# Earlier weight prefetch and key stacking on the DMA queue, weight rescaling moved from ScalarE to GpSimd, and first layer-norm variance and root batched over all eight rows

A Trainium2 kernel in raw Bass, reviewed for correctness before it was run.

## The reference

~~~python
import numpy as np
import jax
import jax.numpy as jnp
def _softmax(x, axis=-1):
    return jax.nn.softmax(x, axis=axis)
def _gelu(x):
    return jax.nn.gelu(x, approximate=True)
def _silu(x):
    return jax.nn.silu(x)
def _sigmoid(x):
    return jax.nn.sigmoid(x)
def _layernorm(x, axis=-1, eps=1e-05):
    m = jnp.mean(x, axis=axis, keepdims=True)
    v = jnp.var(x, axis=axis, keepdims=True)
    return (x - m) / jnp.sqrt(v + eps)
def _scatter_add(tgt, idx, src, axis=0):
    return tgt.at[idx].add(src)
def _segment_sum(src, seg, n):
    return jax.ops.segment_sum(src, seg, n)
kernel_name = 'mk_xattn_ffn_d2_seqx_r2_599342'
def setup_inputs(seed: int=0):
    np.random.seed(seed)
    _w = jnp.asarray
    def _rec_inputs():
        import jax
        import jax.numpy as jnp
        _rk = jax.random.key(seed)
        x = -0.0002928 + 1 * jax.random.normal(jax.random.fold_in(_rk, 1), (8, 100, 512), jnp.float32)
        _lenS = 100 - jax.random.randint(jax.random.fold_in(_rk, 7), (8,), 0, max(1, 100 // 4) + 1, jnp.int32)
        _lenS2 = 722 - jax.random.randint(jax.random.fold_in(_rk, 8), (8,), 0, max(1, 722 // 4) + 1, jnp.int32)
        _ctx_1024P = jax.random.normal(jax.random.fold_in(_rk, 11), (8, 16, 512), jnp.float32)
        _ctx_1024c = jax.random.dirichlet(jax.random.fold_in(_rk, 511), 0.3 * jnp.ones((16,), jnp.float32), (8, 722))
        _ctx_1024t = jnp.einsum('bsk,bkd->bsd', _ctx_1024c, _ctx_1024P)
        _ctx_1024t = _ctx_1024t * jax.lax.rsqrt(jnp.mean(jnp.square(_ctx_1024t)) + 1e-12) * 0.953939
        ctx_1024 = 2.81802e-05 + 1.00001 * (_ctx_1024t + 0.3 * jax.random.normal(jax.random.fold_in(_rk, 611), (8, 722, 512), jnp.float32))
        return (x, ctx_1024)
    x, ctx_1024 = _rec_inputs()
    def _L0_xattn_setup():
        import jax, jax.numpy as jnp
        import numpy as np
        D_MODEL = 512
        N_HEADS = 16
        HEAD_DIM = D_MODEL // N_HEADS
        key = jax.random.key(seed)
        k1, k2, k3, k4, k5, k6 = jax.random.split(key, 6)
        B, T_q, T_kv = (4, 512, 2048)
        s = 1.0 / np.sqrt(D_MODEL)
        return {'query': jax.random.normal(k1, (B, T_q, D_MODEL), dtype=jnp.float32), 'kv_source': jax.random.normal(k2, (B, T_kv, D_MODEL), dtype=jnp.float32), 'w_q': jax.random.normal(k3, (D_MODEL, D_MODEL), dtype=jnp.float32) * s, 'w_k': jax.random.normal(k4, (D_MODEL, D_MODEL), dtype=jnp.float32) * s, 'w_v': jax.random.normal(k5, (D_MODEL, D_MODEL), dtype=jnp.float32) * s, 'w_o': jax.random.normal(k6, (D_MODEL, D_MODEL), dtype=jnp.float32) * s}
    _L0_xattn_all = _L0_xattn_setup()
    _L0_xattn_in = {k: v for k, v in _L0_xattn_all.items() if k in ('w_q', 'w_k', 'w_v', 'w_o')}
    del _L0_xattn_all
    def _L0_ffn_setup():
        import jax, jax.numpy as jnp
        import numpy as np
        DIM = 512
        NUM_EXPERTS = 8
        ACTIVE_EXPERTS = 2
        EXPERT_DIM = 1024
        key = jax.random.key(seed)
        k1, k2, k3, k4 = jax.random.split(key, 4)
        x = jax.random.normal(k1, (1, 1024, DIM), dtype=jnp.float32)
        gate_w = jax.random.normal(k2, (NUM_EXPERTS, DIM), dtype=jnp.float32) * 0.02
        balance_bias = jnp.zeros((NUM_EXPERTS,), dtype=jnp.float32)
        w1 = jax.random.normal(k3, (NUM_EXPERTS, EXPERT_DIM, DIM), dtype=jnp.float32) * 0.02
        w2 = jax.random.normal(k4, (NUM_EXPERTS, DIM, EXPERT_DIM), dtype=jnp.float32) * 0.02
        return {'x': x, 'gate_w': gate_w, 'balance_bias': balance_bias, 'w1': w1, 'w2': w2}
    _L0_ffn_all = _L0_ffn_setup()
    _L0_ffn_in = {k: v for k, v in _L0_ffn_all.items() if k in ('gate_w', 'balance_bias', 'w1', 'w2')}
    del _L0_ffn_all
    def _L1_xattn_setup():
        import jax, jax.numpy as jnp
        import numpy as np
        D_MODEL = 512
        NUM_HEADS = 16
        D_K = D_MODEL // NUM_HEADS
        key = jax.random.key(seed)
        ks = jax.random.split(key, 11)
        B, L = (4, 1024)
        s = 0.02
        return {'query': jax.random.normal(ks[0], (B, L, D_MODEL), jnp.float32), 'key': jax.random.normal(ks[1], (B, L, D_MODEL), jnp.float32), 'value': jax.random.normal(ks[2], (B, L, D_MODEL), jnp.float32), 'Wq': jax.random.normal(ks[3], (D_MODEL, D_MODEL), jnp.float32) * s, 'bq': jnp.zeros((D_MODEL,), jnp.float32), 'Wk': jax.random.normal(ks[4], (D_MODEL, D_MODEL), jnp.float32) * s, 'bk': jnp.zeros((D_MODEL,), jnp.float32), 'Wv': jax.random.normal(ks[5], (D_MODEL, D_MODEL), jnp.float32) * s, 'bv': jnp.zeros((D_MODEL,), jnp.float32), 'Wo': jax.random.normal(ks[6], (D_MODEL, D_MODEL), jnp.float32) * s, 'bo': jnp.zeros((D_MODEL,), jnp.float32)}
    _L1_xattn_all = _L1_xattn_setup()
    _L1_xattn_in = {k: v for k, v in _L1_xattn_all.items() if k in ('Wq', 'bq', 'Wk', 'bk', 'Wv', 'bv', 'Wo', 'bo')}
    del _L1_xattn_all
    def _L1_ffn_setup():
        import jax, jax.numpy as jnp
        import numpy as np
        B, T, D, E, H = (8, 1024, 512, 8, 128)
        LN_EPS = 1e-05
        key = jax.random.key(seed)
        ks = jax.random.split(key, 4)
        return {'x': jax.random.normal(ks[0], (B, T, D), dtype=jnp.float32), 'Wg': jax.random.normal(ks[1], (E, D), dtype=jnp.float32) * 0.02, 'ln_scale': jnp.ones((E, D), dtype=jnp.float32), 'ln_bias': jnp.zeros((E, D), dtype=jnp.float32), 'W1': jax.random.normal(ks[2], (E, D, H), dtype=jnp.float32) * 0.02, 'b1': jnp.zeros((E, H), dtype=jnp.float32), 'W2': jax.random.normal(ks[3], (E, H, D), dtype=jnp.float32) * 0.02, 'b2': jnp.zeros((E, D), dtype=jnp.float32)}
    _L1_ffn_all = _L1_ffn_setup()
    _L1_ffn_in = {k: v for k, v in _L1_ffn_all.items() if k in ('Wg', 'ln_scale', 'ln_bias', 'W1', 'b1', 'W2', 'b2')}
    del _L1_ffn_all
    return {'x': x, 'ctx_1024': ctx_1024, 'L0_xattn_w_q': _L0_xattn_in['w_q'], 'L0_xattn_w_k': _L0_xattn_in['w_k'], 'L0_xattn_w_v': _L0_xattn_in['w_v'], 'L0_xattn_w_o': _L0_xattn_in['w_o'], 'L0_ffn_gate_w': _L0_ffn_in['gate_w'], 'L0_ffn_balance_bias': _L0_ffn_in['balance_bias'], 'L0_ffn_w1': _L0_ffn_in['w1'], 'L0_ffn_w2': _L0_ffn_in['w2'], 'L1_xattn_Wq': _L1_xattn_in['Wq'], 'L1_xattn_bq': _L1_xattn_in['bq'], 'L1_xattn_Wk': _L1_xattn_in['Wk'], 'L1_xattn_bk': _L1_xattn_in['bk'], 'L1_xattn_Wv': _L1_xattn_in['Wv'], 'L1_xattn_bv': _L1_xattn_in['bv'], 'L1_xattn_Wo': _L1_xattn_in['Wo'], 'L1_xattn_bo': _L1_xattn_in['bo'], 'L1_ffn_Wg': _L1_ffn_in['Wg'], 'L1_ffn_ln_scale': _L1_ffn_in['ln_scale'], 'L1_ffn_ln_bias': _L1_ffn_in['ln_bias'], 'L1_ffn_W1': _L1_ffn_in['W1'], 'L1_ffn_b1': _L1_ffn_in['b1'], 'L1_ffn_W2': _L1_ffn_in['W2'], 'L1_ffn_b2': _L1_ffn_in['b2']}
def reference(x, ctx_1024, L0_xattn_w_q, L0_xattn_w_k, L0_xattn_w_v, L0_xattn_w_o, L0_ffn_gate_w, L0_ffn_balance_bias, L0_ffn_w1, L0_ffn_w2, L1_xattn_Wq, L1_xattn_bq, L1_xattn_Wk, L1_xattn_bk, L1_xattn_Wv, L1_xattn_bv, L1_xattn_Wo, L1_xattn_bo, L1_ffn_Wg, L1_ffn_ln_scale, L1_ffn_ln_bias, L1_ffn_W1, L1_ffn_b1, L1_ffn_W2, L1_ffn_b2):
    import jax
    import jax.numpy as jnp
    def _L0_xattn_ref(query, kv_source, w_q, w_k, w_v, w_o):
        import jax, jax.numpy as jnp
        import numpy as np
        D_MODEL = 512
        N_HEADS = 16
        HEAD_DIM = D_MODEL // N_HEADS
        B, T_q, _ = query.shape
        T_kv = kv_source.shape[1]
        q = (query @ w_q.T).reshape(B, T_q, N_HEADS, HEAD_DIM)
        k = (kv_source @ w_k.T).reshape(B, T_kv, N_HEADS, HEAD_DIM)
        v = (kv_source @ w_v.T).reshape(B, T_kv, N_HEADS, HEAD_DIM)
        scale = HEAD_DIM ** (-0.5)
        attn = jax.nn.softmax(jnp.einsum('bqhd,bkhd->bhqk', q, k) * scale, axis=-1)
        out = jnp.einsum('bhqk,bkhd->bqhd', attn, v).reshape(B, T_q, D_MODEL)
        return out @ w_o.T
    def _L0_ffn_ref(x, gate_w, balance_bias, w1, w2):
        import jax, jax.numpy as jnp
        import numpy as np
        DIM = 512
        NUM_EXPERTS = 8
        ACTIVE_EXPERTS = 2
        EXPERT_DIM = 1024
        B, S, D = x.shape
        T = B * S
        xf = x.reshape(T, D)
        gate_logits = jnp.einsum('td,ed->te', xf, gate_w)
        gate_scores = jax.nn.sigmoid(gate_logits + balance_bias)
        topk_scores, topk_idx = jax.lax.top_k(gate_scores, ACTIVE_EXPERTS)
        topk_scores = topk_scores / (topk_scores.sum(axis=-1, keepdims=True) + 1e-06)
        comb = jnp.zeros((T, NUM_EXPERTS), dtype=x.dtype)
        comb = comb.at[jnp.arange(T)[:, None], topk_idx].add(topk_scores)
        h = jax.nn.silu(jnp.einsum('td,ehd->teh', xf, w1))
        expert_out = jnp.einsum('teh,edh->ted', h, w2)
        out = jnp.einsum('te,ted->td', comb, expert_out)
        return out.reshape(B, S, D)
    def _L1_xattn_ref(query, key, value, Wq, bq, Wk, bk, Wv, bv, Wo, bo):
        import jax, jax.numpy as jnp
        import numpy as np
        D_MODEL = 512
        NUM_HEADS = 16
        D_K = D_MODEL // NUM_HEADS
        B, Lq, _ = query.shape
        Lk = key.shape[1]
        q = (query @ Wq.T + bq).reshape(B, Lq, NUM_HEADS, D_K).transpose(0, 2, 1, 3)
        k = (key @ Wk.T + bk).reshape(B, Lk, NUM_HEADS, D_K).transpose(0, 2, 1, 3)
        v = (value @ Wv.T + bv).reshape(B, Lk, NUM_HEADS, D_K).transpose(0, 2, 1, 3)
        scores = jnp.einsum('bhqd,bhkd->bhqk', q, k) / jnp.sqrt(jnp.float32(D_K))
        attn = jax.nn.softmax(scores, axis=-1)
        out = jnp.einsum('bhqk,bhkd->bhqd', attn, v)
        out = out.transpose(0, 2, 1, 3).reshape(B, Lq, D_MODEL)
        return out @ Wo.T + bo
    def _L1_ffn_ref(x, Wg, ln_scale, ln_bias, W1, b1, W2, b2):
        import jax, jax.numpy as jnp
        import numpy as np
        B, T, D, E, H = (8, 1024, 512, 8, 128)
        LN_EPS = 1e-05
        Bs, Ts, Ds = x.shape
        xt = x.reshape(Bs * Ts, Ds)
        logits = xt @ Wg.T
        top1 = jnp.argmax(logits, axis=-1)
        mu = jnp.mean(xt, axis=-1, keepdims=True)
        var = jnp.mean(jnp.square(xt - mu), axis=-1, keepdims=True)
        xhat = (xt - mu) * jax.lax.rsqrt(var + LN_EPS)
        n_experts = Wg.shape[0]
        def body(y, p):
            s_e, b_e, w1, bb1, w2, bb2, eid = p
            h = jax.nn.gelu((xhat * s_e + b_e) @ w1 + bb1, approximate=False)
            out = h @ w2 + bb2
            mask = (top1 == eid)[:, None].astype(out.dtype)
            return (y + mask * out, None)
        y0 = jnp.zeros_like(xt)
        y, _ = jax.lax.scan(body, y0, (ln_scale, ln_bias, W1, b1, W2, b2, jnp.arange(n_experts)))
        return y.reshape(Bs, Ts, Ds)
    x = x + _L0_xattn_ref(_layernorm(x, axis=-1), ctx_1024, L0_xattn_w_q, L0_xattn_w_k, L0_xattn_w_v, L0_xattn_w_o)
    x = x + _L0_ffn_ref(_layernorm(x, axis=-1), L0_ffn_gate_w, L0_ffn_balance_bias, L0_ffn_w1, L0_ffn_w2)
    x = x + _L1_xattn_ref(_layernorm(x, axis=-1), ctx_1024, ctx_1024, L1_xattn_Wq, L1_xattn_bq, L1_xattn_Wk, L1_xattn_bk, L1_xattn_Wv, L1_xattn_bv, L1_xattn_Wo, L1_xattn_bo)
    x = x + _L1_ffn_ref(_layernorm(x, axis=-1), L1_ffn_Wg, L1_ffn_ln_scale, L1_ffn_ln_bias, L1_ffn_W1, L1_ffn_b1, L1_ffn_W2, L1_ffn_b2)
    return x
_drawn_inputs = setup_inputs
def setup_inputs(seed=0):
    import zlib
    import numpy as np
    out = dict(_drawn_inputs(seed))
    spreads = {'L0_ffn_balance_bias': (0.0, 0.1),
     'L1_xattn_bq': (0.0, 0.8),
     'L1_xattn_bk': (0.0, 0.8),
     'L1_xattn_bv': (0.0, 0.1),
     'L1_xattn_bo': (0.0, 0.1),
     'L1_ffn_ln_scale': (1.0, 0.6),
     'L1_ffn_ln_bias': (0.0, 0.8),
     'L1_ffn_b1': (0.0, 0.682),
     'L1_ffn_b2': (0.0, 0.1)}
    factors = {'L1_xattn_Wq': 6.306, 'L1_xattn_Wk': 6.229}
    for name, (base, spread) in spreads.items():
        noise = np.random.default_rng([zlib.crc32(name.encode()), seed]).standard_normal(out[name].shape)
        drawn = base * np.exp(spread * noise) if base else spread * noise
        out[name] = jnp.asarray(drawn.astype(out[name].dtype))
    for name, factor in factors.items():
        out[name] = (out[name] * factor).astype(out[name].dtype)
    return out
~~~

## The kernel before

This version passed the check below.

Parts that the change does not touch are left out, as marked.

~~~python
from contextlib import ExitStack
import concourse.bass as bass
import numpy as np
from concourse import mybir
NB, TQ, D = 8, 100, 512
NT = NB * TQ
NK = 722
NH, DH = 16, 32
NE = 8
HID0 = 1024
HID1 = 128
P = 128
C = D // P
HALF_K = NK // 2
HALF_T = NT // 2
KT_TILES = -(-NK // P)
LAST_K = NK - (KT_TILES - 1) * P
HT = HID0 // P
W_SCALE = 256.0
UNSCALE = 1.0 / W_SCALE
Q_UNSCALE = UNSCALE / float(np.sqrt(DH))
LN_EPS = 1e-5
def key_rows(t):
    return LAST_K if t == KT_TILES - 1 else P
UNITS = [("V", 0), ("K", 0, 0), ("K", 0, 1), ("V", 1), ("K", 1, 0), ("V", 2), ("K", 1, 1),
         ("K", 2, 0), ("V", 3), ("K", 2, 1), ("V", 4), ("K", 3, 0), ("V", 5), ("K", 3, 1)]
NU = len(UNITS)
STEPS = NH + 2
K_UNIT = {(u[1], u[2]): n for n, u in enumerate(UNITS) if u[0] == "K"}
PAIR_LAST = [K_UNIT[(1, 1)], K_UNIT[(3, 1)]]
# ... lines 31 to 40 left out
PASSES_AT = pass_steps()
ENDS_AT = [[u for u, c, k in step if (c, k) == (C - 1, 2)] for step in PASSES_AT]
# ... lines 43 to 45 left out
def build(nc, a):
    fp32, fp16, u32 = mybir.dt.float32, mybir.dt.float16, mybir.dt.uint32
    ALU = mybir.AluOpType
    ACT = mybir.ActivationFunctionType
    AX = mybir.AxisListType
    ctx = ExitStack()
    with ctx:
        def sb(name, shape, dt=fp32):
            return ctx.enter_context(nc.sbuf_tensor(name, shape, dt))
        def sem(name):
            return ctx.enter_context(nc.semaphore(name))
# ... lines 57 to 61 left out
        QT = xTf[:, :, :].rearrange("p c t -> p (c t)").bitcast(fp16).rearrange(
            "p (s c t) -> p s c t", s=2, c=C)
        W = sb("W", [P, 4, 2, C, D], fp16)
# ... lines 65 to 85 left out
        AREA = 28144
# ... lines 87 to 94 left out
        KT = part(C * NK, fp16).rearrange("p (s g n) -> p s g n", s=2, g=C)
        kst_at = at[0]
        Kst = part(NH * NK // 2, fp16).rearrange("p (h n) -> p h n", h=NH)
        V = [part(KT_TILES * NH * DH, fp16).rearrange("p (t h s d) -> p t h s d", t=KT_TILES, h=NH, s=2)
# ... lines 99 to 103 left out
        PT = [part(KT_TILES * P, fp16).rearrange("p (s t q) -> p s t q", s=2, t=KT_TILES) for _ in range(2)]
# ... lines 105 to 140 left out
        psum = ctx.enter_context(nc.psum_tensor("psum", [P, 8, 512], fp32))
        S_BANK, T_BANK, O_BANK, J_BANK = 0, 2, 4, 6
        hidden_bias = psum[:, O_BANK, NB * NE:NB * NE + NE]
        LOGITS_OUT = (15, 20)
        SPREAD_BANKS = (O_BANK + 1, J_BANK + 1)
# ... lines 146 to 173 left out
        OT_AT = {2 * k: k for k in range(NB - 1)}
        PROD_AT = {2 * k + 2 + i: (k, i) for k in range(NB - 1) for i in range(2)}
        ADD_AT = {2 * k + 4: k for k in range(NB - 1)}
        MOMENTS_AT = {2 * k + 5: k for k in range(NB - 1)}
        APPLY_AT = {2 * k + 6: k for k in range(6)}
        LNT_AT = {2 * k + 7: k for k in range(6)}
        def weight_chunks_at(s, layer, b):
            if b == NB - 2 and 4 <= s < 8:
                return [(layer, 3, s - 4)]
# ... lines 183 to 186 left out
            return []
        def expert_chunks_at(s, layer, b):
            if layer == 0 and b == NB - 1 and 12 <= s < 16:
                return [s - 12]
# ... lines 191 to 195 left out
        W_ORDER = ((0, 1, 2, 3), (2, 0, 1, 3))
        def w_count(layer, k, c):
            return 16 * layer + 4 * W_ORDER[layer].index(k) + c + 1
        def head(gb, par, h):
# ... lines 200 to 202 left out
        def _(sp):
            def load_weights(layer, k):
                sp.dma_start(Wf[layer][k], a[("wk", "wv", "wq", "wo")[k] + str(layer)]).then_inc(w_in[k], 16)
            def apart():
                sp.wait_ge(x_in, 16)
# ... lines 208 to 210 left out
            def stack_q(b, par):
                for r in range(3):
                    for j in range(4):
                        src = QT[32 * j:32 * j + 32, r // 2, :, bass.ds(b * TQ, TQ)]
                        sp.dma_start(Qst[par][32 * r:32 * r + 32, j:NH:4, :], src).then_inc(qst_in[par], 16)
            def stack_k(gb, pair):
                sp.wait_ge(proj_lo, gb * NU + PAIR_LAST[pair] + 1)
                for r in range(3):
                    for j in range(4):
                        sp.dma_start(Kst[32 * r:32 * r + 32, 8 * pair + j:8 * pair + 8:4, :],
                                     KT[32 * j:32 * j + 32, r % 2, 2 * pair:2 * pair + 2, :])\
                            .then_inc(kst_in[pair], 16)
            sp.dma_start(ctxF[:, :, :], a["ctx"][0]).then_inc(ctx_in, 16)
            load_weights(0, 0)
# ... lines 225 to 235 left out
            sp.dma_start(bal[0:TQ, 0, :], a["bal"].partition_broadcast(TQ)).then_inc(small_in, 16)
            sp.dma_start(bvB[0:TQ, :], a["bv"].partition_broadcast(TQ)).then_inc(small_in, 16)
            sp.dma_start(lnsT[:, :, :], a["lns"]).then_inc(small_in, 16)
            sp.dma_start(lnbT[:, :, :], a["lnb"]).then_inc(small_in, 16)
            sp.dma_start(b1T[:, :], a["b1"]).then_inc(small_in, 16)
            for layer in range(2):
                g0 = layer * NB
                if layer == 1:
                    sp.wait_ge(fw_split, 2 * NE)
                    load_ctx(0)
                sp.wait_ge(ctx_split, g0 + 1)
                load_ctx(1)
                if layer == 1:
                    sp.wait_ge(y_ps, 2 * C * NE)
                    sp.dma_start(boB[0:TQ, :], a["bo"].partition_broadcast(TQ)).then_inc(bo_in, 16)
                sp.wait_ge(q_lo, 8 * layer + 8)
                stack_q(0, 0)
                stack_k(g0, 0)
                stack_k(g0, 1)
                def next_stacks(b, gb, par):
                    stack_q(b + 1, 1 - par)
                    for pair in range(2):
                        stack_k(gb + 1, pair)
                with sp.Fori(0, 3) as i:
                    for par in range(2):
                        b, gb = 2 * i + par, g0 + 2 * i + par
                        sp.wait_ge(ctx_split, gb + 2)
                        apart()
                        load_ctx(b + 2)
                        next_stacks(b, gb, par)
                sp.wait_ge(ctx_split, g0 + NB)
                load_weights(layer, 3)
                if layer == 0:
                    sp.wait_ge(proj_ps, (NB - 1) * NU)
                    load_weights(1, 2)
                next_stacks(NB - 2, g0 + NB - 2, 0)
                sp.wait_ge(proj_ps, (g0 + NB) * NU)
                sp.wait_ge(w_split, w_count(layer, 3, 3))
                if layer == 0:
                    load_weights(1, 0)
                    load_weights(1, 1)
                    sp.wait_ge(w_split, w_count(1, 0, 3))
                    sp.dma_start(wf, a["w1_0"][0]).then_inc(wf_in, 16)
                    sp.wait_ge(fw_split, 1)
                    sp.dma_start(wf, a["w2_0"][0]).then_inc(wf_in, 16)
                    with sp.Fori(1, NE) as e:
                        sp.wait_ge(fw_split, 2 * e)
                        apart()
                        sp.dma_start(wf, a["w1_0"][bass.ds(e, 1), :, :].rearrange("o p n -> p (o n)"))\
                            .then_inc(wf_in, 16)
                        sp.wait_ge(fw_split, 2 * e + 1)
                        apart()
                        sp.dma_start(wf, a["w2_0"][bass.ds(e, 1), :, :].rearrange("o p n -> p (o n)"))\
                            .then_inc(wf_in, 16)
                else:
                    sp.dma_start(wf, a["w1_1"]).then_inc(wf_in, 16)
                    sp.dma_start(b2f[0:NE, :], a["b2"]).then_inc(b2_in, 16)
                    sp.wait_ge(fw_split, 2 * NE + 1)
                    sp.wait_ge(bh_ps, 1)
                    sp.dma_start(wf, a["w2_1"]).then_inc(wf_in, 16)
            for b in range(NB):
                sp.wait_ge(x_new, NB + b + 1)
                sp.dma_start(a["out"][:, b, :], x[0:TQ, b, :]).then_inc(out_written, 16)
            sp.wait_ge(out_written, 16 * NB)
        @block.gpsimd
        def _(pool):
            def split_ctx(gb, par):
                pool.wait_ge(ctx_in, 16 * (gb + 1))
                pool.sem_inc(ctx_begun, 1)
                nc.gpsimd.tensor_copy(ctxH[par][:, 0, :, :], ctxF[:, :, :]).then_inc(ctx_hi, 1)
                pool.wait_ge(ctx_hi, gb)
                nc.gpsimd.tensor_tensor(ctxH[par][:, 1, :, :], ctxF[:, :, :], ctxH[par][:, 0, :, :], ALU.subtract)\
                    .then_inc(ctx_split, 1)
            def norm_root(n, b):
                pool.wait_ge(ln_var, NB * n + b + 1)
                nc.gpsimd.tensor_tensor(rstd[0:TQ, b:b + 1], ve[0:TQ, b:b + 1], mhalf[0:TQ, :], ALU.pow)\
                    .then_inc(ln_rs, 1)
            def weight_low(n, layer, k, c):
                pool.wait_ge(w_scaled, n + 1)
                nc.gpsimd.tensor_tensor(W[:, k, 1, c, :], Wf[layer][k][:, c, :], W[:, k, 0, c, :], ALU.subtract)\
                    .then_inc(w_split, 1)
            def w1_low(k):
                pool.wait_ge(w_scaled, 2 * C + k + 1)
                ins = nc.gpsimd.tensor_tensor(w1[:, 1, k, :], wf1[:, k, :], w1[:, 0, k, :], ALU.subtract)
                if k == C - 1:
                    ins.then_inc(fw_split, 1)
            pool.wait_ge(const_set, 1)
            for layer in range(2):
                g0 = layer * NB
                if layer == 1:
                    pool.wait_ge(h_ps, 2 * HT * NE)
                    split_ctx(g0, 0)
                for b in range(NB):
                    norm_root(2 * layer, b)
                split_ctx(g0 + 1, 1)
                with pool.Fori(0, 3) as i:
                    for par in range(2):
                        gb = g0 + 2 * i + par
                        pool.wait_ge(proj_ps, (gb + 1) * NU)
                        split_ctx(gb + 2, par)
                n = 0
                for s in range(STEPS):
                    for chunk in weight_chunks_at(s, layer, NB - 1):
                        weight_low(n, *chunk)
                        n += 1
                    for k in expert_chunks_at(s, layer, NB - 1):
                        w1_low(k)
                    if s in MOMENTS_AT:
                        norm_root(2 * layer + 1, MOMENTS_AT[s])
                norm_root(2 * layer + 1, NB - 1)
        @block.tensor
        def _(pe):
            mm = nc.tensor.matmul
            def bank(k, rows, cols):
                return psum[0:rows, k, 0:cols]
            def rows_transpose(k, b, done):
                for c in range(C):
                    last = nc.tensor.transpose(psum[:, k, c * TQ:(c + 1) * TQ],
                                               tok[0:TQ, b, c * P:(c + 1) * P], ident[0:TQ, 0:TQ])
                last.then_inc(done, 1)
# ... lines 356 to 365 left out
            def queries(layer, us):
                for u in us:
                    g, half = u // 2, u % 2
                    if u == 0:
                        pe.wait_ge(w_split, w_count(layer, 2, 3))
                        pe.wait_ge(ts_lo, NB * 2 * layer + NB)
                    if u >= 2:
# ... lines 373 to 381 left out
            def project(layer, gb, par, u, c, passes=range(3), static_first=False):
                begins = c == 0 and passes[0] == 0
                if begins:
                    if u == 0:
                        pe.wait_ge(ctx_split, gb + 1)
                    if static_first and u < 2:
                        if u == 0:
                            pe.wait_ge(w_split, w_count(layer, 1, 3))
                        if layer == 1:
                            pe.wait_ge(y_mul, 2 * C * NE)
                    else:
                        pe.wait_ge(proj_lo, gb * NU + u - 1)
                k = J_BANK + u % 2
                ends = dict(first=c == 0, last=c == C - 1, passes=passes)
# ... lines 396 to 413 left out
                if c == C - 1 and passes[-1] == 2:
                    ins.then_inc(proj_ps, 1)
            def score(gb, par, h, first):
                if h % 8 == 0:
# ... lines 418 to 434 left out
            def values(gb, par, h):
                if h == 0:
                    pe.wait_ge(proj_lo, (gb + 1) * NU)
                pe.wait_ge(pt_lo, 2 * (gb * NH + h + 1))
                half, k = h // 8, h % 8
# ... lines 440 to 447 left out
            def output_transpose(layer, k):
# ... lines 449 to 452 left out
                elif k == 0:
                    pe.wait_ge(proj_lo, NB * (layer + 1) * NU)
                else:
                    pe.wait_ge(ot_lo, NB * layer + k)
# ... lines 457 to 461 left out
            def output_product(layer, k, half):
                if k == 0 and half == 0:
                    pe.wait_ge(w_split, w_count(layer, 3, 3))
                if half == 0:
                    pe.wait_ge(ot_lo, NB * layer + k + 1)
# ... lines 467 to 518 left out
            def hidden_biases(e0):
                if e0 == 0:
                    pe.wait_ge(wf_in, 16 * (2 * NE + 1))
                    pe.wait_ge(attn_rows, 4 * NB - 1)
                for e in (e0, e0 + 1):
# ... lines 524 to 528 left out
            def spread_gates(layer, half):
                pe.wait_ge(g_done, 1 if layer == 0 else 2 + half)
                pe.wait_ge(id16_set, 1)
                if half == 0:
# ... lines 533 to 545 left out
            def mask_rows():
                pe.wait_ge(bh_out, 1)
                pe.wait_ge(ts_lo, 4 * NB)
                for half in range(2):
# ... lines 550 to 552 left out
                    last.then_inc(mask_ps, 1)
            def expert(xe, first, layer, between):
                pe.wait_ge(fw_split, 2 * xe + 1)
                for n in range(2 * HT):
# ... lines 557 to 597 left out
            for layer in range(2):
# ... lines 599 to 640 left out
                if layer == 0:
                    expert(0, True, 0, {**tail, ("h", 9): [lambda: spread_gates(0, 0), lambda: spread_gates(0, 1)],
                                        ("h", 15): [lambda: pe.wait_ge(comb_out, 16)]})
                    with pe.Fori(1, NE) as e:
                        expert(e, False, 0, {})
                else:
                    def before_output():
                        pe.wait_ge(comb_out, 32)
                        pe.wait_ge(mask_out, 2)
                        pe.wait_ge(b2_split, 1)
                    expert(NE, True, 1, {
                        **tail, ("h", 3): [last_gate, lambda: spread_gates(1, 0)],
                        ("h", 6): [lambda: spread_gates(1, 1), mask_rows],
                        ("h", 15): [before_output],
                        ("y", 5): [lambda b=b: y_rows(1, b) for b in range(4)],
                        ("y", 7): [lambda b=b: y_rows(1, b) for b in range(4, 8)]})
        @block.scalar
        def _(act):
            copy = ACT.Copy
            def weight_high(layer, k, c):
                if c == 0:
                    act.wait_ge(w_in[k], 16 * (layer + 1))
                nc.scalar.activation(W[:, k, 0, c, :], Wf[layer][k][:, c, :], copy, scale=W_SCALE).then_inc(w_hi, 1)
            def rescale(weights):
                nc.scalar.activation(weights, weights, copy, scale=W_SCALE).then_inc(w_scaled, 1)
            def block_high(c, e):
                if c == 0 and e == 0:
                    act.wait_ge(wf_in, 16 * (2 * NE + 1))
                    act.wait_ge(lns_scaled, 1)
                nc.scalar.activation(w1e[:, 0, c, e, :], wfe[:, c, e, :], copy, scale=lnsT[:, c, e:e + 1])\
                    .then_inc(w1m_hi, 1)
            def norm_high(n, b, k, keep):
                act.wait_ge(ts_ps, NB * n + b + 1)
                src = psum[:, k, 0:C * TQ].rearrange("p (c t) -> p c t", c=C)
                if keep:
                    nc.scalar.activation(xTf[:, :, b * TQ:(b + 1) * TQ], src, copy)
                nc.scalar.activation(xT[:, 0, :, b * TQ:(b + 1) * TQ], src, copy).then_inc(ts_hi, 1)
            def output_high(layer, b):
                act.wait_ge(ot_ps, NB * layer + b + 1)
                nc.scalar.activation(xT[:, 0, :, b * TQ:(b + 1) * TQ],
                                     psum[:, J_BANK, 0:C * TQ].rearrange("p (c t) -> p c t", c=C), copy)\
                    .then_inc(ot_hi, 1)
            def queries_high(layer):
                for u in range(2 * C):
                    g, half = u // 2, u % 2
                    act.wait_ge(q_ps, 8 * layer + u + 1)
                    nc.scalar.activation(QT[:, 0, g, half * HALF_T:(half + 1) * HALF_T],
                                         psum[:, O_BANK + u % 2, 0:HALF_T], copy, scale=Q_UNSCALE)\
                        .then_inc(q_hi, 1)
            def unit_high(gb, par, u, very_first=False):
                act.wait_ge(proj_ps, gb * NU + u + 1)
                k = J_BANK + u % 2
                if UNITS[u][0] == "K":
# ... lines 694 to 697 left out
                else:
                    t = UNITS[u][1]
                    r = key_rows(t)
                    out, src = V[par][0:r, t, :, 0, :], psum[0:r, k, :].rearrange("p (h d) -> p h d", h=NH)
                nc.scalar.activation(out, src, copy, scale=UNSCALE).then_inc(proj_hi, 1)
            def probabilities(gb, par, h):
                act.wait_ge(maxed, gb * NH + h + 1)
# ... lines 705 to 708 left out
            def probsT_high(gb, h, first):
                if h >= 2 or not first:
                    act.wait_ge(pv, gb * NH + h - 1)
                for k in range(2):
                    act.wait_ge(probsT, 2 * (gb * NH + h) + k + 1)
                    nc.scalar.activation(PT[h % 2][:, 0, 3 * k:3 * k + 3, 0:TQ],
                                         psum[:, T_BANK + k, 0:3 * TQ].rearrange("p (t q) -> p t q", t=3), copy)\
                        .then_inc(pt_hi, 1)
            def attend(layer, b, gb, par, first=False, more=True):
                last_batch = not more
                for s in range(NH if more else STEPS + 1):
                    if s == 0 and not first:
                        for u in ENDS_AT[NH - 1]:
                            unit_high(gb, par, u)
                    if s > 0 and more:
                        for u in ENDS_AT[s - 1]:
                            unit_high(gb + 1, 1 - par, u)
                    if last_batch and s - 1 in OT_AT:
                        output_high(layer, OT_AT[s - 1])
                    if last_batch and s - 1 in LNT_AT:
                        norm_high(2 * layer + 1, LNT_AT[s - 1], J_BANK, True)
                    if (s > 0 or not first) and s <= NH:
                        probsT_high(*head(gb, par, s - 1)[::2], first)
                    if s < NH:
                        probabilities(gb, par, s)
                    for lay, k, c in weight_chunks_at(s, layer, b):
                        weight_high(lay, k, c)
                        if last_batch:
                            act.wait_ge(w_hi, w_count(lay, k, c))
                            rescale(Wf[lay][k][:, c, :])
                    for c, e in expert_blocks_at(s, layer, b):
                        block_high(c, e)
                    for k in expert_chunks_at(s, layer, b):
                        if k == 0:
                            act.wait_ge(w_split, w_count(1, 1, 3))
                        w1_high(0, k)
                        act.wait_ge(fw_hi, k + 1)
                        rescale(wf1[:, k, :])
            def piece_high(xe, which, k, out, src):
                act.wait_ge(wf_in, 16 * (2 * xe + which + 1))
                nc.scalar.activation(out, src, copy, scale=W_SCALE).then_inc(fw_hi, 1)
            def w1_high(xe, k):
                piece_high(xe, 0, k, w1[:, 0, k, :], wf1[:, k, :])
            def w2_high(xe, k):
                piece_high(xe, 1, k, w2[:, 0, 2 * k:2 * k + 2, :],
                           wf[:, 2 * k * D:(2 * k + 2) * D].rearrange("p (j n) -> p j n", j=2))
            def comb_out_of(layer, half):
                for e in range(NE):
                    n = half * NE + e
                    act.wait_ge(comb_ps, 16 * layer + n + 1)
                    nc.scalar.activation(comb[:, e, half * HALF_T:(half + 1) * HALF_T],
                                         psum[:, SPREAD_BANKS[n % 2], 0:HALF_T], copy).then_inc(comb_out, 1)
            def expert0(xe, first):
                if not first:
                    for k in range(C):
                        w1_high(xe, k)
                for n in range(2 * HT):
                    half, j = n // HT, n % HT
                    act.wait_ge(h_ps, xe * 2 * HT + n + 1)
                    if not (first and n < 4):
                        act.wait_ge(h_lo, xe * 2 * HT + n - 3)
                    src = psum[:, n % 4, 0:HALF_T]
                    nc.scalar.activation(hs[n % 4], src, ACT.Silu, scale=UNSCALE)
                    nc.scalar.activation(hc[:, 0, j, half * HALF_T:(half + 1) * HALF_T], src, ACT.Silu,
                                         scale=UNSCALE).then_inc(h_act, 1)
                    if first and n in (0, 2):
                        norm_high(1, NB - 2 + n // 2, J_BANK, True)
# ... lines 776 to 784 left out
            def expert1():
# ... lines 786 to 802 left out
                act.wait_ge(b2_in, 16)
                nc.scalar.activation(b2h[0:NE, 0, :], b2f[0:NE, :], copy, scale=W_SCALE).then_inc(b2_hi, 1)
                norm_high(3, NB - 1, J_BANK, True)
                comb_out_of(1, 0)
                high(0)
                for n in range(2, 2 * HT):
                    gelu(n)
                    high(n - 1)
                    if n == 6:
                        comb_out_of(1, 1)
                        for half in range(2):
                            act.wait_ge(mask_ps, half + 1)
                            nc.scalar.activation(maskT[0:NE, half * HALF_T:(half + 1) * HALF_T],
                                                 psum[0:NE, O_BANK + 2 * half, 0:HALF_T], copy).then_inc(mask_out, 1)
                    if n >= 8 and n % 2 == 0:
                        w2_high(xe, n // 2 - 4)
                high(2 * HT - 1)
            for layer in range(2):
# ... lines 821 to 824 left out
                if layer == 0:
                    act.wait_ge(ctx_in, 16)
                    for c in range(C):
                        nc.scalar.activation(ctxH[0][:, 0, c, :], ctxF[:, c, :], copy).then_inc(ctx0_hi, 1)
                    for k in (0, 1):
                        for c in range(C):
                            weight_high(0, k, c)
                    act.wait_ge(w_split, w_count(0, 1, 3))
                units(range(0, 6))
                if layer == 0:
                    act.wait_ge(ident_in, 16)
                    nc.scalar.activation(ident16[:, :], ident[:, :], copy).then_inc(id16_set, 1)
                    for c in range(C):
                        weight_high(0, 2, c)
# ... lines 839 to 859 left out
        def _(dve):
            v = nc.vector
            def low(out, src, scale, high):
                return v.scalar_tensor_tensor(out, src, scale, high, ALU.mult, ALU.subtract)
            def weight_low(layer, k, c):
                dve.wait_ge(w_hi, w_count(layer, k, c))
                low(W[:, k, 1, c, :], Wf[layer][k][:, c, :], W_SCALE, W[:, k, 0, c, :]).then_inc(w_split, 1)
            def block_low(c, e):
                dve.wait_ge(w1m_hi, NE * c + e + 1)
                ins = low(w1e[:, 1, c, e, :], wfe[:, c, e, :], lnsT[:, c, e:e + 1], w1e[:, 0, c, e, :])
                if c == C - 1 and e == NE - 1:
                    ins.then_inc(fw_split, 1)
            def norm_stats(n, b):
                v.bn_stats(bst[0:TQ, b, :], x[0:TQ, b, :]).then_inc(ln_st, 1)
            def norm_moments(n, b):
                dve.wait_ge(ln_st, NB * n + b + 1)
                v.bn_aggr(mv[0:TQ, b, :], bst[0:TQ, b, :]).then_inc(ln_ag, 1)
            def norm_variance(n, b):
                dve.wait_ge(ln_ag, NB * n + b + 1)
                v.tensor_scalar(ve[0:TQ, b:b + 1], mv[0:TQ, b, 1:2], LN_EPS, None, ALU.add).then_inc(ln_var, 1)
            def norm_apply(n, b):
                dve.wait_ge(ln_rs, NB * n + b + 1)
                v.tensor_scalar(tok[0:TQ, b, :], x[0:TQ, b, :], mv[0:TQ, b, 0:1], rstd[0:TQ, b:b + 1],
                                ALU.subtract, ALU.mult).then_inc(ln_out, 1)
            def norm_low(n, b, k):
                dve.wait_ge(ts_hi, NB * n + b + 1)
                cols = slice(b * TQ, (b + 1) * TQ)
                low(xT[:, 1, :, cols], psum[:, k, 0:C * TQ].rearrange("p (c t) -> p c t", c=C), 1.0,
                    xT[:, 0, :, cols]).then_inc(ts_lo, 1)
            def output_low(layer, b):
                dve.wait_ge(ot_hi, NB * layer + b + 1)
                cols = slice(b * TQ, (b + 1) * TQ)
                low(xT[:, 1, :, cols], psum[:, J_BANK, 0:C * TQ].rearrange("p (c t) -> p c t", c=C), 1.0,
                    xT[:, 0, :, cols]).then_inc(ot_lo, 1)
            def output_add(layer, b):
                dve.wait_ge(o_ps, NB * layer + b + 1)
                if layer == 1:
                    dve.wait_ge(bo_add, NB)
                v.scalar_tensor_tensor(x[0:TQ, b, :], psum[0:TQ, J_BANK + 1, :], UNSCALE, x[0:TQ, b, :],
                                       ALU.mult, ALU.add).then_inc(o_add, 1)
            def output_stats(layer, b):
                dve.wait_ge(o_add, NB * layer + b + 1)
# ... lines 902 to 909 left out
            def unit_low(gb, par, u):
                dve.wait_ge(proj_hi, gb * NU + u + 1)
                k = J_BANK + u % 2
                if UNITS[u][0] == "K":
# ... lines 914 to 931 left out
            def normalise(layer, b, gb, par, half):
# ... lines 933 to 935 left out
                v.tensor_reduce(red[0:TQ, :, :], psum[0:TQ, O_BANK + half, :].rearrange("q (h s d) -> q h d s", h=8, s=2),
                                AX.X, ALU.add).then_inc(norm_chain, 1)
                dve.wait_ge(norm_chain, 2 * n + 2)
                w = D // 2
# ... lines 940 to 942 left out
            def value_bias(b, gb):
                dve.wait_ge(attn_rows, 2 * gb + 2)
                rows = tok[0:TQ, bass.ds(b, 1), :].rearrange("q o d -> q (o d)")
                v.tensor_tensor(rows, rows, bvB[0:TQ, :], ALU.add).then_inc(attn_out, 1)
            def finish_rows(layer, b, gb, par):
                normalise(layer, b, gb, par, 1)
                if layer == 1:
                    value_bias(b, gb)
            def attend(layer, b, gb, par, first=False, more=True, split_out=False):
# ... lines 952 to 987 left out
                if last_batch:
                    finish_rows(layer, b, gb, par)
            def find_top(n, src, bs=range(NB)):
                for b in bs:
                    last = v.max(g_m[0:TQ, b, :], src[0:TQ, b, :])
# ... lines 993 to 1004 left out
            def route_two():
                dve.wait_ge(g_exp, 1)
                v.tensor_scalar(g_1[0:TQ, :, :], g_e[0:TQ, :, :], 1.0, None, ALU.add).then_inc(g_chain, 1)
                dve.wait_ge(g_chain, 1)
                v.reciprocal(g_s[0:TQ, :, :], g_1[0:TQ, :, :]).then_inc(g_chain, 1)
# ... lines 1010 to 1013 left out
                v.tensor_tensor(g_2[0:TQ, :, :], expert_ids, g_f[0:TQ, :, 1:2].broadcast_to(full),
                                ALU.is_equal).then_inc(g_chain, 1)
                v.tensor_tensor(g_n[0:TQ, :], g_m[0:TQ, :, 0], g_m[0:TQ, :, 1], ALU.add).then_inc(g_chain, 1)
                dve.wait_ge(g_chain, 8)
                v.tensor_tensor(g_c[0:TQ, :, :], g_1[0:TQ, :, :], g_2[0:TQ, :, :], ALU.add).then_inc(g_chain, 1)
                v.tensor_scalar(g_n[0:TQ, :], g_n[0:TQ, :], 1e-6, None, ALU.add).then_inc(g_chain, 1)
                dve.wait_ge(g_chain, 10)
                v.tensor_tensor(g_1[0:TQ, :, :], g_c[0:TQ, :, :], g_s[0:TQ, :, :], ALU.mult).then_inc(g_chain, 1)
                v.reciprocal(g_m[0:TQ, :, 0], g_n[0:TQ, :]).then_inc(g_chain, 1)
                dve.wait_ge(g_chain, 12)
                v.tensor_tensor(g_c[0:TQ, :, :], g_1[0:TQ, :, :], g_m[0:TQ, :, 0:1].broadcast_to(full),
                                ALU.mult).then_inc(g_chain, 1)
                dve.wait_ge(g_chain, 13)
                v.tensor_copy(g_h[0:TQ, 0, :, :], g_c[0:TQ, :, :]).then_inc(g_chain, 1)
# ... lines 1028 to 1051 left out
            def y_sum(xe, u):
                half, m = u // C, u % C
                cols = slice(half * HALF_T, (half + 1) * HALF_T)
                dve.wait_ge(y_mul, xe * 2 * C + u + 1)
                v.tensor_tensor(yT[:, m, cols], yT[:, m, cols], ytmp[u % 2], ALU.add).then_inc(y_add, 1)
            def y_pieces(xe, us):
                for u in us:
# ... lines 1059 to 1062 left out
            def w1_low(xe, k):
                dve.wait_ge(fw_hi, 8 * xe + k + 1)
                ins = low(w1[:, 1, k, :], wf1[:, k, :], W_SCALE, w1[:, 0, k, :])
                if k == C - 1:
                    ins.then_inc(fw_split, 1)
            def w2_low(xe, k, done):
                dve.wait_ge(fw_hi, done)
                ins = low(w2[:, 1, 2 * k:2 * k + 2, :].rearrange("p j n -> p (j n)"),
                          wf[:, 2 * k * D:(2 * k + 2) * D], W_SCALE,
# ... lines 1072 to 1106 left out
            def expert1():
# ... lines 1108 to 1112 left out
                dve.wait_ge(bh_ps, 1)
                v.tensor_tensor(biasH[:, :], hidden_bias, b1T[:, :], ALU.add).then_inc(bh_out, 1)
                logits_out(0)
                norm_low(3, NB - 2, J_BANK)
# ... lines 1117 to 1119 left out
                dve.wait_ge(b2_hi, 1)
                low(b2h[0:NE, 1, :], b2f[0:NE, :], W_SCALE, b2h[0:NE, 0, :]).then_inc(b2_split, 1)
                for n in range(2 * HT):
                    half, j = n // HT, n % HT
# ... lines 1124 to 1145 left out
            def query_biases():
                dve.wait_ge(bias_in, 64)
                dve.wait_ge(bias_split, 1)
                v.tensor_scalar(padB[0:1, :, :], biasF[0:1, :, :], W_SCALE, None, ALU.mult)
                v.tensor_scalar(biasHi[32:33, :, :], biasF[32:33, :, :], W_SCALE, None, ALU.mult).then_inc(bias_split, 1)
                dve.wait_ge(bias_split, 2)
                low(padB[32:33, :, :], biasF[32:33, :, :], W_SCALE, biasHi[32:33, :, :]).then_inc(bias_split, 1)
                dve.wait_ge(bias_split, 3)
            for layer in range(2):
# ... lines 1155 to 1158 left out
                if layer == 0:
# ... lines 1160 to 1163 left out
                    for k in (0, 1):
                        for c in range(C):
                            weight_low(0, k, c)
                    dve.wait_ge(x_in, 16)
                    for b in range(NB):
                        norm_stats(0, b)
                    unit(0)
                    query_biases()
                    unit(1)
                else:
                    unit(0)
                    unit(1)
                    for b in range(NB):
                        x_update(0, b)
                    for b in range(NB):
                        dve.wait_ge(x_new, b + 1)
                        norm_stats(2, b)
                for b in range(NB):
                    norm_moments(n0, b)
                unit(2)
                for b in range(NB):
                    norm_variance(n0, b)
                unit(3)
                for b in range(NB):
                    norm_apply(n0, b)
                unit(4)
                unit(5)
                if layer == 0:
                    for c in range(C):
                        weight_low(0, 2, c)
                for b in range(NB):
                    norm_low(n0, b, T_BANK + b % 2)
                unit(6)
                unit(7)
                queries_low(layer)
                if layer == 0:
                    dve.wait_ge(small_in, 16 * 8)
                    v.tensor_scalar(lnsT[:, :, :], lnsT[:, :, :], W_SCALE, None, ALU.mult).then_inc(lns_scaled, 1)
                else:
                    dve.wait_ge(bo_in, 16)
                    for b in range(NB):
                        v.tensor_tensor(x[0:TQ, b, :], x[0:TQ, b, :], boB[0:TQ, :], ALU.add).then_inc(bo_add, 1)
                for k in range(2):
                    v.memset(Pr[k][0:TQ, NK:KT_TILES * P], 0.0)
# ... lines 1208 to 1225 left out
                else:
                    expert1()
                    for us, bs in ((range(0, 6), range(0, 4)), (range(6, 8), range(4, 8))):
                        for u in us:
                            half, m = u // C, u % C
                            dve.wait_ge(y_ps, 2 * C * NE + u + 1)
                            v.tensor_scalar(yT[:, m, half * HALF_T:(half + 1) * HALF_T], psum[:, 4 + u % 4, 0:HALF_T],
                                            UNSCALE, None, ALU.mult).then_inc(y_mul, 1)
                        for b in bs:
                            x_update(1, b)
def kernel(x, ctx_1024, L0_xattn_w_q, L0_xattn_w_k, L0_xattn_w_v, L0_xattn_w_o, L0_ffn_gate_w,
# ... lines 1237 to 1267 left out
    for name, value in arrays.items():
        value = np.ascontiguousarray(value)
        feeds[f"in_{name}"] = value
        a[name] = nc.dram_tensor(f"in_{name}", value.shape, mybir.dt.from_np(value.dtype), kind="ExternalInput").ap()
    a["out"] = nc.dram_tensor("out_rows", (TQ, NB, D), mybir.dt.float32, kind="ExternalOutput").ap()
# ... lines 1273 to 1276 left out
~~~

## The change

The change shortens the serial stretches around each layer's first and last batch. The sync queue stacks the first half of the keys before it waits for the queries. It also fetches the next weights between the two key stacks of the last batch, as soon as their buffers are free. GpSimd multiplies the next phase's weights by 256 one step ahead, so that ScalarE only makes the fp16 high part with scale 1.0. The eight per-batch variance and root instructions at the start of each layer become one each, with the semaphores advanced by eight.

~~~diff
--- before.py
+++ after.py
@@ -247,16 +247,17 @@
                 load_ctx(1)
                 if layer == 1:
                     sp.wait_ge(y_ps, 2 * C * NE)
                     sp.dma_start(boB[0:TQ, :], a["bo"].partition_broadcast(TQ)).then_inc(bo_in, 16)
+                stack_k(g0, 0)
                 sp.wait_ge(q_lo, 8 * layer + 8)
                 stack_q(0, 0)
-                stack_k(g0, 0)
                 stack_k(g0, 1)
-                def next_stacks(b, gb, par):
+                def next_stacks(b, gb, par, between=lambda: None):
                     stack_q(b + 1, 1 - par)
-                    for pair in range(2):
-                        stack_k(gb + 1, pair)
+                    stack_k(gb + 1, 0)
+                    between()
+                    stack_k(gb + 1, 1)
                 with sp.Fori(0, 3) as i:
                     for par in range(2):
                         b, gb = 2 * i + par, g0 + 2 * i + par
                         sp.wait_ge(ctx_split, gb + 2)
@@ -267,13 +268,18 @@
                 load_weights(layer, 3)
                 if layer == 0:
                     sp.wait_ge(proj_ps, (NB - 1) * NU)
                     load_weights(1, 2)
-                next_stacks(NB - 2, g0 + NB - 2, 0)
+                def next_weights():
+                    sp.wait_ge(w_split, w_count(layer, 3, 3))
+                    if layer == 0:
+                        load_weights(1, 0)
+                    else:
+                        sp.wait_ge(proj_ps, (g0 + NB - 1) * NU)
+                        sp.dma_start(wf, a["w1_1"]).then_inc(wf_in, 16)
+                next_stacks(NB - 2, g0 + NB - 2, 0, next_weights)
                 sp.wait_ge(proj_ps, (g0 + NB) * NU)
-                sp.wait_ge(w_split, w_count(layer, 3, 3))
                 if layer == 0:
-                    load_weights(1, 0)
                     load_weights(1, 1)
                     sp.wait_ge(w_split, w_count(1, 0, 3))
                     sp.dma_start(wf, a["w1_0"][0]).then_inc(wf_in, 16)
                     sp.wait_ge(fw_split, 1)
@@ -287,9 +293,8 @@
                         apart()
                         sp.dma_start(wf, a["w2_0"][bass.ds(e, 1), :, :].rearrange("o p n -> p (o n)"))\
                             .then_inc(wf_in, 16)
                 else:
-                    sp.dma_start(wf, a["w1_1"]).then_inc(wf_in, 16)
                     sp.dma_start(b2f[0:NE, :], a["b2"]).then_inc(b2_in, 16)
                     sp.wait_ge(fw_split, 2 * NE + 1)
                     sp.wait_ge(bh_ps, 1)
                     sp.dma_start(wf, a["w2_1"]).then_inc(wf_in, 16)
@@ -309,14 +314,26 @@
             def norm_root(n, b):
                 pool.wait_ge(ln_var, NB * n + b + 1)
                 nc.gpsimd.tensor_tensor(rstd[0:TQ, b:b + 1], ve[0:TQ, b:b + 1], mhalf[0:TQ, :], ALU.pow)\
                     .then_inc(ln_rs, 1)
-            def weight_low(n, layer, k, c):
-                pool.wait_ge(w_scaled, n + 1)
+            def norm_roots(n):
+                pool.wait_ge(ln_var, NB * n + NB)
+                nc.gpsimd.tensor_tensor(rstd[0:TQ, :], ve[0:TQ, :], mhalf[0:TQ, :].broadcast_to([TQ, NB]), ALU.pow)\
+                    .then_inc(ln_rs, NB)
+            def rescale(weights):
+                nc.gpsimd.tensor_scalar(weights, weights, W_SCALE, None, ALU.mult).then_inc(w_scaled, 1)
+            def weight_scale(layer, k, c):
+                pool.wait_ge(w_in[k], 16 * (layer + 1))
+                rescale(Wf[layer][k][:, c, :])
+            def w1_scale(k):
+                pool.wait_ge(wf_in, 16)
+                rescale(wf1[:, k, :])
+            def weight_low(layer, k, c):
+                pool.wait_ge(w_hi, w_count(layer, k, c))
                 nc.gpsimd.tensor_tensor(W[:, k, 1, c, :], Wf[layer][k][:, c, :], W[:, k, 0, c, :], ALU.subtract)\
                     .then_inc(w_split, 1)
             def w1_low(k):
-                pool.wait_ge(w_scaled, 2 * C + k + 1)
+                pool.wait_ge(fw_hi, k + 1)
                 ins = nc.gpsimd.tensor_tensor(w1[:, 1, k, :], wf1[:, k, :], w1[:, 0, k, :], ALU.subtract)
                 if k == C - 1:
                     ins.then_inc(fw_split, 1)
             pool.wait_ge(const_set, 1)
@@ -324,21 +341,22 @@
                 g0 = layer * NB
                 if layer == 1:
                     pool.wait_ge(h_ps, 2 * HT * NE)
                     split_ctx(g0, 0)
-                for b in range(NB):
-                    norm_root(2 * layer, b)
+                norm_roots(2 * layer)
                 split_ctx(g0 + 1, 1)
                 with pool.Fori(0, 3) as i:
                     for par in range(2):
                         gb = g0 + 2 * i + par
                         pool.wait_ge(proj_ps, (gb + 1) * NU)
                         split_ctx(gb + 2, par)
-                n = 0
                 for s in range(STEPS):
+                    for chunk in weight_chunks_at(s + 1, layer, NB - 1):
+                        weight_scale(*chunk)
+                    for k in expert_chunks_at(s + 1, layer, NB - 1):
+                        w1_scale(k)
                     for chunk in weight_chunks_at(s, layer, NB - 1):
-                        weight_low(n, *chunk)
-                        n += 1
+                        weight_low(*chunk)
                     for k in expert_chunks_at(s, layer, NB - 1):
                         w1_low(k)
                     if s in MOMENTS_AT:
                         norm_root(2 * layer + 1, MOMENTS_AT[s])
@@ -656,14 +674,12 @@
                         ("y", 7): [lambda b=b: y_rows(1, b) for b in range(4, 8)]})
         @block.scalar
         def _(act):
             copy = ACT.Copy
-            def weight_high(layer, k, c):
+            def weight_high(layer, k, c, scale=W_SCALE):
                 if c == 0:
                     act.wait_ge(w_in[k], 16 * (layer + 1))
-                nc.scalar.activation(W[:, k, 0, c, :], Wf[layer][k][:, c, :], copy, scale=W_SCALE).then_inc(w_hi, 1)
-            def rescale(weights):
-                nc.scalar.activation(weights, weights, copy, scale=W_SCALE).then_inc(w_scaled, 1)
+                nc.scalar.activation(W[:, k, 0, c, :], Wf[layer][k][:, c, :], copy, scale=scale).then_inc(w_hi, 1)
             def block_high(c, e):
                 if c == 0 and e == 0:
                     act.wait_ge(wf_in, 16 * (2 * NE + 1))
                     act.wait_ge(lns_scaled, 1)
@@ -731,27 +747,26 @@
                         probsT_high(*head(gb, par, s - 1)[::2], first)
                     if s < NH:
                         probabilities(gb, par, s)
                     for lay, k, c in weight_chunks_at(s, layer, b):
-                        weight_high(lay, k, c)
                         if last_batch:
-                            act.wait_ge(w_hi, w_count(lay, k, c))
-                            rescale(Wf[lay][k][:, c, :])
+                            n = 4 * k + c
+                            act.wait_ge(w_scaled, n + 1)
+                        weight_high(lay, k, c, 1.0 if last_batch else W_SCALE)
                     for c, e in expert_blocks_at(s, layer, b):
                         block_high(c, e)
                     for k in expert_chunks_at(s, layer, b):
                         if k == 0:
                             act.wait_ge(w_split, w_count(1, 1, 3))
-                        w1_high(0, k)
-                        act.wait_ge(fw_hi, k + 1)
-                        rescale(wf1[:, k, :])
-            def piece_high(xe, which, k, out, src):
+                        act.wait_ge(w_scaled, 2 * C + k + 1)
+                        w1_high(0, k, 1.0)
+            def piece_high(xe, which, out, src, scale=W_SCALE):
                 act.wait_ge(wf_in, 16 * (2 * xe + which + 1))
-                nc.scalar.activation(out, src, copy, scale=W_SCALE).then_inc(fw_hi, 1)
-            def w1_high(xe, k):
-                piece_high(xe, 0, k, w1[:, 0, k, :], wf1[:, k, :])
+                nc.scalar.activation(out, src, copy, scale=scale).then_inc(fw_hi, 1)
+            def w1_high(xe, k, scale=W_SCALE):
+                piece_high(xe, 0, w1[:, 0, k, :], wf1[:, k, :], scale)
             def w2_high(xe, k):
-                piece_high(xe, 1, k, w2[:, 0, 2 * k:2 * k + 2, :],
+                piece_high(xe, 1, w2[:, 0, 2 * k:2 * k + 2, :],
                            wf[:, 2 * k * D:(2 * k + 2) * D].rearrange("p (j n) -> p j n", j=2))
             def comb_out_of(layer, half):
                 for e in range(NE):
                     n = half * NE + e
@@ -876,8 +891,11 @@
                 v.bn_aggr(mv[0:TQ, b, :], bst[0:TQ, b, :]).then_inc(ln_ag, 1)
             def norm_variance(n, b):
                 dve.wait_ge(ln_ag, NB * n + b + 1)
                 v.tensor_scalar(ve[0:TQ, b:b + 1], mv[0:TQ, b, 1:2], LN_EPS, None, ALU.add).then_inc(ln_var, 1)
+            def norm_variances(n):
+                dve.wait_ge(ln_ag, NB * n + NB)
+                v.tensor_scalar(ve[0:TQ, :], mv[0:TQ, :, 1], LN_EPS, None, ALU.add).then_inc(ln_var, NB)
             def norm_apply(n, b):
                 dve.wait_ge(ln_rs, NB * n + b + 1)
                 v.tensor_scalar(tok[0:TQ, b, :], x[0:TQ, b, :], mv[0:TQ, b, 0:1], rstd[0:TQ, b:b + 1],
                                 ALU.subtract, ALU.mult).then_inc(ln_out, 1)
@@ -1180,10 +1198,9 @@
                         norm_stats(2, b)
                 for b in range(NB):
                     norm_moments(n0, b)
                 unit(2)
-                for b in range(NB):
-                    norm_variance(n0, b)
+                norm_variances(n0)
                 unit(3)
                 for b in range(NB):
                     norm_apply(n0, b)
                 unit(4)
~~~

## The check

The check is the build for the chip, then a run in the instruction-level simulator with its race detector on. The run must end, and the outputs must be finite and agree with the reference within bounds. The ways it can end:

A. it passes
B. a data race: two accesses to the same memory (SBUF, PSUM or DRAM) that nothing orders, a PSUM bank conflict among them
C. a semaphore race: a wait that different increments can meet, or an increment or clear that is not ordered with a wait and can change what the wait sees
D. deadlock or hang: instructions wait on each other for ever, whether the build finds the cycle, the simulator stops, or the run times out
E. NaN or inf turns up in an output or on the way
F. wrong values: finite, but they differ from the reference by more than the check allows
G. a read of memory that was never written or still holds another tile's data, or an access out of bounds
H. the build refuses the kernel: no space, an operand or instruction that the hardware rules do not allow, or a check of the builder such as low-precision accumulation
I. the chip stops the program with an error

## The review, before the run

**Early `stack_k(g0, 0)`.** It still waits for `proj_lo >= gb*NU + 7`, because `PAIR_LAST[0]` is 6. VectorE runs `unit(6)` before `queries_low`, so the stack needs nothing that comes after it. The source is KT pair 0, while units 7 and later write pair 1.
- Layer 0: the last `weight_low(0, 2, c)` precedes `unit(6)` in VectorE order, so a `Wf[0]` laid over Kst would already be consumed.
- Layer 1: every `x_update(0, b)` also precedes `unit(6)`.
- `boB` is read after `queries_low`. The old code already stacked pair 0 after `q_lo` alone, so `boB` cannot lie in the half of Kst that `stack_k(g0, 0)` writes.

**Early weight loads.** This place deserves the least trust, because the aliasing lines are hidden.
- Adding up the parts helps: ctxF 2888 words, two ctxH of 2888, KT 2888, Kst 5776, V 6144, Qst 1600, Pr 1536 and PT 1536 give exactly `AREA = 28144`.
- The kept waits fit `Wf[.][3]` and `Wf[1][0]` in ctxF, `Wf[1][2]` in ctxH[0] and `Wf[1][1]` in ctxH[1].
- `wf` (4096 words) would then cover ctxF and part of ctxH[0]. That matches its layer-0 wait `w_count(1, 0, 3)`.
- Under that layout `Wf[1][0]` needs only `w_split >= 16`. The layer-1 `wf` needs `w_split >= 32` and `proj_ps >= (g0 + NB - 1) * NU`. Both waits are present.
- `wf_in` no longer implies that batch 15 is fully projected. `block_high` may write w1e over ctxH[1], but ScalarE has already passed the last `unit_high` wait (`proj_ps >= 224`) at `s == 0` of the last batch. VectorE follows through `w1m_hi`.
- `w_split >= 16` is reached inside `attend` of batch 6 and does not need `stack_k(7, 1)`, so there is no cycle on the sync queue.

**`w_scaled`.** Only GpSimd increments it now. The order is (1,0,0..3), (1,1,0..3), then four w1 chunks. ScalarE waits for `4*k + c + 1` and then `2*C + k + 1`, which agree. The look-ahead `s + 1` would miss a chunk at step 0. The expert chunks start at 12 and follow eight weight chunks, which fits steps 3 to 10.

**`w_hi` and `fw_hi`.** `w_count(1, 0, 0)` is 21, after 16 layer-0 chunks and four for (1,2). GpSimd's later subtract waits for ScalarE's copy, which itself waited for the scaling, so write and reads are ordered. GpSimd's `w_split` increments come after VectorE's through `maxed` and `w_hi`.

**Cycle between ScalarE and GpSimd.** ScalarE step s needs GpSimd step s−1, which follows `norm_root` of step s−2. For s = 7 that is the variance of row 0, from VectorE step 5 or 6. It should need ScalarE no further than step 6. `w1_scale(0)` at step 11 needs `w_split >= 24`, which GpSimd reached at step 6. ScalarE's wait for `w_count(1, 1, 3)` at step 12 is met at GpSimd step 10.

**Batched norm.**
- `ln_var` and `ln_rs` advance 8, then eight singles, then 8 again, so each `NB * n + b + 1` wait keeps its meaning.
- `ve` reuse is ordered by the earlier `norm_apply` waits, and `rstd` reuse by GpSimd's wait on `ln_var`, which VectorE raises after the earlier `norm_apply`.
- `mv[0:TQ, :, 1]` and the broadcast `mhalf` are both [100, 8].
- `then_inc(ln_rs, NB)`, like `then_inc(ln_var, NB)`, is an unusual form: the Trainium skill's overview lists compute increments of 1. The builder takes a value argument and nothing shown refuses 8.

**Signatures.** The visible callers of `piece_high`, `w1_high` and `weight_low` match the new forms. Later experts keep `scale=W_SCALE`.

**Numerics.** Multiplying by 256 is exact, so the high and low parts are the same values as before.

Chances: A 81%, B 6%, C 1%, D 4%, E 1%, F 2%, G 1%, H 4%, I 0%.

Forecast: A

## The result

The version passed the check.

## Which parts matter

Each of these was run through the same check:

- the change without its part at lines 251 to 275 (from `sp.wait_ge(q_lo, 8 * layer + 8)`) of the kernel before: deadlocked ("DeadlockException: Deadlock detected! / simulate(): machine quiescent with 29 timeline(s) still parked — deadlock: /   core 0 I-13841: parked on SemWait { wait: SyncWait { sync_type: semaphore, id: 163, ant_name: Some("wf_in"), wait_mode: sem_ge_imm, wait_value: Some(272), wait_reg: None }, receive_overhead_ns: 4 }")

## Why

**The prefetch of `w1_1`.** This is the one place a left-out run decides.

- Layer 0 puts 16 loads on `wf_in` (eight experts, two each), so it reaches 256. The load of `a["w1_1"]` brings it to 272. The change deletes that load after the last batch and issues it in `next_weights()` instead.
- Without the part at lines 251 to 275 the deletion stays and the new load is gone. The run deadlocked, and the one parked wait the message names is on `wf_in` for 272.
- The waiters for it in the printed code are `block_high` on ScalarE and `hidden_biases` on TensorE, both with `16 * (2 * NE + 1)` = 272. The tool does not say which one is I-13841.
- In the sync program the next load on `wf_in` is `w2_1`. It stands behind `sp.wait_ge(fw_split, 2 * NE + 1)` = 17. The 17th increment comes from the last `block_low`, which follows `w1m_hi` from `block_high`, which waits for 272. The queue therefore waits for ScalarE, and ScalarE for the queue.
- With the part in, the load is issued exactly once and the ring is open.

**The earlier overwrite of `wf`.** Two waits guard the new load.

- `w_count(1, 3, 3)` = 32 means the last layer-1 weight is split.
- `proj_ps >= (g0 + NB - 1) * NU` = 15 * 14 = 210 means batch 14, the last user of `ctxH[0]`, is projected.
- This fits a `wf` over ctxF and part of ctxH[0], a layout inferred from sizes.
- Dropping the 210 wait would still leave `stack_k(gb + 1, 0)` ahead of the load on the same queue: its wait for `proj_lo >= 15 * 14 + 7` = 217 already follows the projection of batch 14 through `unit_high` and `unit_low`. Not run.
- For layer 0, `w_count(0, 3, 3)` = 16 guards `load_weights(1, 0)`.

**Waiting between the two key stacks.** `w_split >= 16` (32 in layer 1) comes from chunks (layer, 3, 0..3) at steps 4 to 7 of batch `NB - 2`. Those steps work on keys that are already stacked, so they do not need `stack_k(gb + 1, 1)`. A weight that became ready only in the last batch could have closed a ring here, if its step needed the second half of the keys. Not run.

**The early `stack_k(g0, 0)`.** It keeps its own wait `proj_lo >= gb * NU + 7`. VectorE does `unit(6)` before `queries_low`, and nothing before that unit needs a later instruction of the sync queue.

**Rescaling on GpSimd.** One chain orders each chunk.

- GpSimd scales and raises `w_scaled`. ScalarE waits for `n + 1` or `2 * C + k + 1` and copies with scale 1.0. GpSimd waits for `w_hi` or `fw_hi` and subtracts.
- Leaving ScalarE at `W_SCALE` here would scale the high part twice. Not run.
- A factor of 256 is a power of two, so high and low keep their old values.

**Batched norm.** `ln_var` and `ln_rs` go 8, then eight single steps to 16, then 24. `norm_apply` waits for `NB * n + b + 1`, which still falls inside the right group. An increment of 1 would have left these waits short. Not run.

**What stays open.** The pass shows that the whole version ends with no race reported and with values in bounds. Much of the layout of the work area and the weight-chunk steps of the last batch stand in left-out lines. The left-out run says nothing about how much margin the `w_split` and `proj_ps` waits have.

## On a chip

A simulator pass does not settle real timing: the Trainium skill's SBUF page says GpSimd and some VectorE instructions exclude each other on a shared port pair for a whole instruction, so the moved scaling may stall either engine. The skill's overview states increments of 1 for compute semaphores, and nothing shown has run `then_inc(ln_rs, NB)` or `ALU.pow` with a broadcast operand on a chip.

## The review in hindsight

The forecast of a pass was right. Its main step was to rebuild the layout from the part sizes, which add up to `AREA = 28144`, and to match each moved load against it: "The layer-1 `wf` needs `w_split >= 32` and `proj_ps >= (g0 + NB - 1) * NU`. Both waits are present." The review named the early loads as the place that deserves the least trust. The only run with a part left out also fails there, but on a missing load and not on the hidden aliasing that the review distrusted.

One real gap remains. The review did not count `wf_in`. It considered what the earlier load might overwrite, and whether the sync queue could cycle on `w_split`, but never wrote 16 loads = 256 and `w1_1` = 272. It did not check that the deletion at the old place is matched by one new load ahead of `sp.wait_ge(fw_split, 2 * NE + 1)`. The diff shows both lines, and that count is what the left-out run turned on. It would have supported the same letter.

## What to carry to other kernels

When a DMA moves to another place in a queue, count its semaphore over the whole program: the load must be issued exactly once, and ahead of any wait in that queue that depends on its data. Here the missing new half of such a move turned into a deadlock on the exact count, 272. Then check that the waits in front of the new place name the last reader of the buffer, since the old place may have been safe through waits that now come later.
